# A change to a kernel

A Trainium2 kernel in Tile for eight cores. Each change is traced through the code before it is run; then its result is given, and at the end why.

## The inputs

From the reference program:

~~~python
kernel_name = 'mk_conv_seq_d1_conv_nhwc96_23ea7d'
~~~

The reference program's inputs, by name, type and shape, before any split over the cores:

~~~text
x: bfloat16 [4, 256, 256, 96]
L0_conv_ln1_g: bfloat16 [96]
L0_conv_ln1_b: bfloat16 [96]
L0_conv_wq: bfloat16 [96, 3, 32]
L0_conv_bq: bfloat16 [3, 32]
L0_conv_wk: bfloat16 [96, 3, 32]
L0_conv_bk: bfloat16 [3, 32]
L0_conv_wv: bfloat16 [96, 3, 32]
L0_conv_bv: bfloat16 [3, 32]
L0_conv_wo: bfloat16 [3, 32, 96]
L0_conv_bo: bfloat16 [96]
L0_conv_ln2_g: bfloat16 [96]
L0_conv_ln2_b: bfloat16 [96]
L0_conv_w1: bfloat16 [96, 384]
L0_conv_b1: bfloat16 [384]
L0_conv_w2: bfloat16 [384, 96]
L0_conv_b2: bfloat16 [96]
~~~

## The kernel

This version passes the check below.

~~~python
from concourse import bass, mybir
from concourse.libnrt import PhysicalAddress, get_dma_mask_from_physical, logical_to_physical_core_id
BF = mybir.dt.bfloat16
F32 = mybir.dt.float32
E = mybir.EngineType
ACTF = mybir.ActivationFunctionType
OP = mybir.AluOpType
NG = 16
NSG = 8
GR = 9
NSEM = GR + 2 * (NG - GR) + NG - GR - 2 + 1
GW = 8
EPS = 1e-6
SAFE = (1e-30, 1e30)
def input_shard_spec():
    return {}
def top(g):
    return 8 * g + 4 if g < GW else 8 * g - 4
def core_phys(arm, r):
    base = arm.logical - arm.logical % 8
    return logical_to_physical_core_id(base + r, arm.node_id_4, trn_type="TRN2")
def kernel(tc, ins, outs):
    nc = tc.nc
    x = ins["x"]
    out = outs[0]
    staging = nc.dram_tensor("staging", [8, NG, 8, 256, 96], BF, kind="Internal").ap()
    me0 = nc.sync.partition_id()
    base = me0 * 128
    wrap = (me0 // 2) * 256 + (1 - me0 % 2) * 128
    xf = x.rearrange("b y c k -> (b y) c k")
    pe, act, dve, pool, sp = nc.tensor, nc.scalar, nc.vector, nc.gpsimd, nc.sync
    def inp(name):
        return ins["L0_conv_" + name]
    with (
        tc.sbuf_pool(name="const", bufs=1) as cst,
        tc.sbuf_pool(name="work", bufs=2) as wk,
        tc.sbuf_pool(name="small", bufs=3) as sm,
    ):
        G = [dict() for _ in range(NG + 1)]
        def load(t, q0, q1, row0):
            n = q1 - q0
            rows = xf[bass.ds(row0, 2 * n)]
            if n == 4:
                main = rows[:, 4:252, :].rearrange("(q r) (w c) k -> r w q (c k)", r=2, c=8)
                for r in range(2):
                    sp.dma_start(out=t[0:124, r * 768 : (r + 1) * 768], in_=main[r])
            else:
                main = rows[:, 4:252, :].rearrange("(q r) (w c) k -> q w r (c k)", r=2, c=8)
                tv = t[:].rearrange("(w q) (r f) -> q w r f", q=4, r=2)
                for q in range(n):
                    sp.dma_start(out=tv[q0 + q, 0:31], in_=main[q])
            te = t[124 + q0 : 124 + q1].rearrange("q (r f) -> q r f", r=2)
            sp.dma_start(out=te[:, :, 0:384], in_=rows[:, 252:256, :].rearrange("(q r) c k -> q r (c k)", r=2))
            sp.dma_start(out=te[:, :, 384:768], in_=rows[:, 0:4, :].rearrange("(q r) c k -> q r (c k)", r=2))
        def loadx(g):
            t = G[g]["x"] = wk.tile([128, 1536], BF, name="x", bufs=13)
            if g != GW:
                load(t, 0, 4, base + top(g))
            else:
                load(t, 0, 2, base + 124)
                load(t, 2, 4, wrap)
        loadx(0)
        ident = cst.tile([128, 128], BF, name="ident")
        dve.memset(ident[:], 1.0)
        pool.affine_select(
            out=ident[:], in_=ident[:], pattern=[[-1, 128]], compare_op=OP.is_equal,
            fill=0.0, base=0, channel_multiplier=1,
        )
        wq = cst.tile([97, 96], BF, name="wq")
        wk_ = cst.tile([97, 96], BF, name="wk")
        wv = cst.tile([97, 96], BF, name="wv")
        wo = cst.tile([97, 96], BF, name="wo")
        w1 = cst.tile([97, 384], BF, name="w1")
        w2 = cst.tile([128, 3, 96], BF, name="w2")
        with tc.psum_pool(name="psetup", bufs=2) as pps:
            for ln, items in (
                ("ln1", (("wq", "bq", wq, 96), ("wk", "bk", wk_, 96), ("wv", "bv", wv, 96))),
                ("ln2", (("w1", "b1", w1, 384),)),
            ):
                gam = cst.tile([96, 1], BF, name=ln + "g")
                gs = cst.tile([96, 1], F32, name=ln + "gs")
                bet = cst.tile([96, 97], BF, name=ln + "b")
                act.dma_start(out=gam[:], in_=inp(ln + "_g").rearrange("(c o) -> c o", o=1))
                dve.memset(bet[:], 0.0)
                act.dma_start(out=bet[:, 96:97], in_=inp(ln + "_b").rearrange("(c o) -> c o", o=1))
                dve.tensor_scalar(out=gs[:], in0=gam[:], scalar1=96.0 ** 0.5, scalar2=None, op0=OP.mult)
                for wn, bn, dst, n in items:
                    raw = cst.tile([96, n], BF, name="raw_" + wn)
                    braw = cst.tile([97, n], BF, name="raw_" + bn)
                    wsrc, bsrc = inp(wn), inp(bn)
                    if len(wsrc.shape) == 3:
                        wsrc = wsrc.rearrange("c h d -> c (h d)")
                        bsrc = bsrc.rearrange("h d -> (h d)")
                    sp.dma_start(out=raw[:], in_=wsrc[:])
                    pool.dma_start(out=braw[96:97], in_=bsrc.rearrange("(o c) -> o c", o=1))
                    pb = pps.tile([97, 384], F32, name="pb")
                    pe.matmul(pb[:, 0:n], lhsT=bet[:], rhs=raw[:], start=True, stop=True)
                    dve.tensor_scalar(out=dst[0:96], in0=raw[:], scalar1=gs[:], scalar2=None, op0=OP.mult)
                    dve.tensor_tensor(out=dst[96:97], in0=pb[96:97, 0:n], in1=braw[96:97], op=OP.add)
        loadx(1)
        act.dma_start(out=wo[0:96], in_=inp("wo").rearrange("h d c -> (h d) c"))
        act.dma_start(out=wo[96:97], in_=inp("bo").rearrange("(o c) -> o c", o=1))
        act.dma_start(out=w2[:], in_=inp("w2").rearrange("(m p) c -> p m c", p=128))
        b2bc = cst.tile([128, 96], BF, name="b2bc")
        act.dma_start(out=b2bc[:], in_=inp("b2").rearrange("(o c) -> o c", o=1).broadcast_to([128, 96]))
        for g in range(2, 4):
            loadx(g)
        eps = cst.tile([128, 1], F32, name="eps")
        dve.memset(eps[:], 96.0 * EPS)
        expo = cst.tile([128, 8], F32, name="expo")
        dve.memset(expo[:], -0.5)
        uTs = [cst.tile([97, 2048], BF, name=f"uT{i}") for i in range(2)]
        OTs = [cst.tile([97, 2048], BF, name=f"OT{i}") for i in range(2)]
        hTs = [cst.tile([97, 2048], BF, name=f"hT{i}") for i in range(2)]
        ones = cst.tile([128, 1], F32, name="ones")
        dve.memset(ones[:], 1.0)
        flags = cst.tile([1, 8], F32, name="flags")
        dve.memset(flags[:], 0.0)
        RX = [cst.tile([128, 7, 1536], BF, name=f"rx{k}") for k in range(2)]
        RI = cst.tile([128, 4 * NG + 4, 12], F32, name="RI")
        Vs = [cst.tile([128, 16, 3, 33], BF, name=f"V{i}") for i in range(3)]
        dve.memset(uTs[0][96:97], 1.0)
        for t in (uTs[1], *OTs, *hTs):
            pool.dma_start(out=t[96:97], in_=uTs[0][96:97])
        for t in Vs:
            pool.memset(t[:, :, :, 32:33], 1.0)
        pps = tc.psum_pool(name="ps", bufs=2)
        ps = pps.__enter__()
        ccm = tc.collective(replica_groups=[list(range(8))], shared_outs=[staging[:], flags[:], *(t[:] for t in RX)], sems=NSEM)
        cc = ccm.__enter__()
        cc.wait_entry_barrier(synchronizes=[staging[:], flags[:], *(t[:] for t in RX)])
        T = {}
        def bn(key, src, j0=0, j1=16):
            def run(g):
                if (g // 2, key) not in T:
                    T[g // 2, key] = sm.tile([128, 32, 3], F32, name="st", bufs=6)
                st = G[g][key] = T[g // 2, key][:, g % 2 * 16 : g % 2 * 16 + 16]
                t = G[g][src]
                for j in range(j0, j1, 2):
                    dve.bn_stats(
                        out=st[:, j : j + 2, :].rearrange("p t s -> p (t s)"),
                        in_=t[:, j * 96 : (j + 2) * 96].rearrange("p (t c) -> p c t", t=2),
                    )
            return run
        def rstd(g, key, n):
            st = T[g // 2, key][:, g % 2 * 16 : g % 2 * 16 + 16 * n]
            ln = sm.tile([128, 32], F32, name="ln", bufs=4)
            rs = sm.tile([128, 32], F32, name="rs", bufs=6)
            act.activation(out=ln[:, 0 : 16 * n], in_=st[:, :, 2], func=ACTF.Ln, bias=eps[:])
            act.activation(out=rs[:, 0 : 16 * n], in_=ln[:, 0 : 16 * n], func=ACTF.Exp, scale=-0.5)
            for k in range(n):
                G[g + k][key + "rs"] = rs[:, 16 * k : 16 * k + 16]
        def RP(g, a):
            if a == 0:
                G[g]["st2rs"] = sm.tile([128, 32], F32, name="rs", bufs=6)
            rs = G[g]["st2rs"][:, 8 * a : 8 * a + 8]
            pool.tensor_scalar(out=rs, in0=G[g]["st2"][:, 8 * a : 8 * a + 8, 2], scalar1=96.0 * EPS, scalar2=None, op0=OP.add)
            pool.tensor_tensor(out=rs, in0=rs, in1=expo[:], op=OP.pow)
        def P2h(g, a, eng):
            if a == 0:
                G[g]["h2"] = wk.tile([128, 1536], BF, name="h2", bufs=2)
                G[g]["xc"] = wk.tile([128, 1536], BF, name="xc", bufs=2)
            sl = slice(8 * a, 8 * a + 8)
            w3, c3, d3 = (G[g][k][:].rearrange("p (j c) -> p j c", j=16)[:, sl] for k in ("win1", "xc", "h2"))
            mean = G[g]["st2"][:, sl, 1].unsqueeze(2).broadcast_to([128, 8, 96])
            scale = G[g]["st2rs"][:, sl].unsqueeze(2).broadcast_to([128, 8, 96])
            eng.tensor_tensor(out=c3, in0=w3, in1=mean, op=OP.subtract)
            eng.tensor_tensor(out=d3, in0=c3, in1=scale, op=OP.mult)
        def apply(g, key, src, dst, bufs, parts):
            st, rs = G[g][key], G[g][key + "rs"]
            d = G[g][dst] = wk.tile([128, 1536], BF, name=dst, bufs=bufs)
            xc = wk.tile([128, 1536], BF, name="xc", bufs=2)
            s3 = G[g][src][:].rearrange("p (j c) -> p j c", j=16)
            c3 = xc[:].rearrange("p (j c) -> p j c", j=16)
            d3 = d[:].rearrange("p (j c) -> p j c", j=16)
            for eng, j0, j1 in parts:
                n = j1 - j0
                mean = st[:, j0:j1, 1].unsqueeze(2).broadcast_to([128, n, 96])
                scale = rs[:, j0:j1].unsqueeze(2).broadcast_to([128, n, 96])
                eng.tensor_tensor(out=c3[:, j0:j1], in0=s3[:, j0:j1], in1=mean, op=OP.subtract)
                eng.tensor_tensor(out=d3[:, j0:j1], in0=c3[:, j0:j1], in1=scale, op=OP.mult)
        whole = [(pool, 0, 16)]
        shared = [(dve, 0, 8), (pool, 8, 16)]
        alone = [(dve, 0, 8), (dve, 8, 16)]
        def R1(g, n=1):
            rstd(g, "st1", n)
        def R2(g, n=1):
            rstd(g, "st2", n)
        def P1(g, parts=whole):
            apply(g, "st1", "x", "u", 3, parts)
        def P2(g, parts=whole):
            apply(g, "st2", "win1", "h2", 2, parts)
        def transpose_in(src, dT, a, by_window):
            tp = ps.tile([128, 1024], BF, name="a", bufs=5)
            for j in range(8):
                pe.transpose(tp[0:96, j * 128 : (j + 1) * 128], src[:, (8 * a + j) * 96 : (8 * a + j + 1) * 96], ident[:])
            if by_window:
                dv = dT[0:96].rearrange("c (w j q) -> c w j q", w=32, j=16)
                dve.tensor_copy(out=dv[:, :, 8 * a : 8 * a + 8], in_=tp[0:96].rearrange("c (j w q) -> c w j q", j=8, w=32))
            else:
                dve.tensor_copy(out=dT[0:96, a * 1024 : (a + 1) * 1024], in_=tp[0:96])
        def UT(g, a):
            transpose_in(G[g]["u"], uTs[g % 2], a, True)
        def HT(g, a):
            transpose_in(G[g]["h2"], hTs[g % 2], a, False)
        def QK(g, a, kdve=False):
            uT = uTs[g % 2]
            if a == 0:
                G[g]["qT"] = wk.tile([96, 2048], BF, name="qT", bufs=3)
                G[g]["kT"] = wk.tile([96, 2048], BF, name="kT", bufs=3)
            for w, dT in ((wq, G[g]["qT"]), (wk_, G[g]["kT"])):
                pq = ps.tile([128, 512], F32, name="a", bufs=5)
                pe.matmul(pq[0:96], lhsT=w[:], rhs=uT[:, a * 512 : (a + 1) * 512], start=True, stop=True)
                if kdve and w is wk_:
                    dve.tensor_copy(out=dT[:, a * 512 : (a + 1) * 512], in_=pq[0:96])
                else:
                    act.copy(out=dT[:, a * 512 : (a + 1) * 512], in_=pq[0:96])
        def VV(g, a):
            uT, V = uTs[g % 2], Vs[g % 3]
            pv = ps.tile([128, 512], F32, name="a", bufs=5)
            for k in range(4):
                p = a * 4 + k
                pe.matmul(pv[:, k * 96 : (k + 1) * 96], lhsT=uT[:, p * 128 : (p + 1) * 128], rhs=wv[:], start=True, stop=True)
            act.copy(
                out=V[:, a * 4 : (a + 1) * 4, :, 0:32],
                in_=pv[:, 0:384].rearrange("t (k h d) -> t k h d", k=4, h=3),
            )
        def S(g, hh, by_head=False):
            qT, kT = G[g]["qT"], G[g]["kT"]
            qv = qT[:].rearrange("c (h p a t) -> c h a p t", h=2, p=8, a=2)
            kv = kT[:].rearrange("c (h p a t) -> c h a p t", h=2, p=8, a=2)
            sb = G[g]["S", hh] = [ps.tile([128, 512], F32, name="s", bufs=3) for _ in range(3)]
            order = [(p, a, h) for p in range(8) for a in range(2) for h in range(3)]
            if by_head:
                order.sort(key=lambda o: o[2])
            for p, a, h in order:
                hs = slice(32 * h, 32 * h + 32)
                pe.matmul(
                    sb[h][64 * a : 64 * a + 64, p * 64 : (p + 1) * 64],
                    lhsT=kv[hs, hh, a, p], rhs=qv[hs, hh, a, p], start=True, stop=True,
                )
        def EX(g, hh):
            pts = G[g]["P", hh] = []
            for h in range(3):
                pt = wk.tile([128, 512], BF, name=f"pt{h}", bufs=2)
                act.activation(out=pt[:], in_=G[g]["S", hh][h][:], func=ACTF.Exp, scale=32.0 ** -0.5)
                pts.append(pt)
        def AV(g, hh):
            V, PT = Vs[g % 3], G[g]["P", hh]
            O = G[g]["O", hh] = [ps.tile([128, 4, 3, 33], F32, name="a", bufs=5) for _ in range(2)]
            for s in range(4):
                for h in range(3):
                    for k in range(2):
                        for a in range(2):
                            p = 2 * s + k
                            rows = slice(64 * a, 64 * a + 64)
                            pe.matmul(
                                O[a][64 * k : 64 * k + 64, s, h, :],
                                lhsT=PT[h][rows, p * 64 : (p + 1) * 64], rhs=V[rows, hh * 8 + p, h, :],
                                start=True, stop=True,
                            )
        def NORM(g, hh):
            O = G[g]["O", hh]
            for a in range(2):
                ri = RI[:, 4 * g + 2 * hh + a]
                dve.reciprocal(out=ri, in_=O[a][:].rearrange("p s h e -> p (s h) e")[:, :, 32])
                o = G[g]["ob", hh, a] = wk.tile([128, 4, 96], BF, name="ob", bufs=6)
                dve.tensor_tensor(
                    out=o[:].rearrange("p s (h d) -> p (s h) d", h=3),
                    in0=O[a][:].rearrange("p s h e -> p (s h) e")[:, :, 0:32],
                    in1=ri.unsqueeze(2).broadcast_to([128, 12, 32]), op=OP.mult,
                )
        def OTt(g, hh, copy=None):
            ov = OTs[g % 2][0:96].rearrange("c (j h w q) -> c h w j q", j=16, h=2, w=16, q=4)
            tp = ps.tile([128, 1024], BF, name="a", bufs=5)
            tv = tp[0:96].rearrange("c (s k a t) -> c s a k t", s=4, k=2, a=2)
            for a in range(2):
                for s in range(4):
                    pe.transpose(tv[:, s, a], G[g]["ob", hh, a][:, s], ident[:])
            (copy or dve.tensor_copy)(out=ov[:, hh], in_=tp[0:96].rearrange("c (w j q) -> c w j q", w=16, j=16))
        def WO(g, b):
            if b == 0:
                G[g]["win1"] = wk.tile([128, 1536], BF, name="win1", bufs=3)
            pw = ps.tile([128, 512], F32, name="a", bufs=5)
            for k in range(4):
                j = 4 * b + k
                pe.matmul(pw[:, k * 96 : (k + 1) * 96], lhsT=OTs[g % 2][:, j * 128 : (j + 1) * 128], rhs=wo[:], start=True, stop=True)
            cs = slice(b * 384, (b + 1) * 384)
            dve.tensor_tensor(out=G[g]["win1"][:, cs], in0=pw[:, 0:384], in1=G[g]["x"][:, cs], op=OP.add)
        def W1B(g):
            pool.tensor_tensor(
                out=G[g]["x"][:].rearrange("p (j c) -> p j c", j=16), in0=G[g]["win1"][:].rearrange("p (j c) -> p j c", j=16),
                in1=b2bc[:].unsqueeze(1).broadcast_to([128, 16, 96]), op=OP.add,
            )
        def UP(g, b):
            phs = G[g]["ph", b] = []
            for m in range(3):
                ph = ps.tile([128, 512], F32, name="s", bufs=3)
                pe.matmul(ph[:], lhsT=w1[:, m * 128 : (m + 1) * 128], rhs=hTs[g % 2][:, b * 512 : (b + 1) * 512], start=True, stop=True)
                phs.append(ph)
        def GE(g, b):
            gts = G[g]["gt", b] = []
            for m in range(3):
                gt = wk.tile([128, 512], BF, name=f"gt{m}", bufs=3)
                act.activation(out=gt[:], in_=G[g]["ph", b][m][:], func=ACTF.Gelu)
                gts.append(gt)
        def DN(g, b):
            gts = G[g]["gt", b]
            py = ps.tile([128, 512], F32, name="a", bufs=5)
            for k in range(4):
                for m in range(3):
                    pe.matmul(py[:, k * 96 : (k + 1) * 96], lhsT=gts[m][:, k * 128 : (k + 1) * 128], rhs=w2[:, m], start=m == 0, stop=m == 2)
            cs = slice(b * 384, (b + 1) * 384)
            dve.tensor_tensor(out=G[g]["x"][:, cs], in0=py[:, 0:384], in1=G[g]["x"][:, cs], op=OP.add)
        flat = out.rearrange("b y c k -> (b y) c k")
        def own(t, q0, q1, rows):
            if q1 - q0 == 4:
                main = rows[:, 4:252, :].rearrange("(q r) (w c) k -> r w q (c k)", r=2, c=8)
                for r in range(2):
                    sp.dma_start(out=main[r], in_=t[0:124, r * 768 : (r + 1) * 768])
            else:
                main = rows[:, 4:252, :].rearrange("(q r) (w c) k -> q w r (c k)", r=2, c=8)
                tv = t[:].rearrange("(w q) (r f) -> q w r f", q=4, r=2)
                for q in range(q1 - q0):
                    sp.dma_start(out=main[q], in_=tv[q0 + q, 0:31])
            te = t[124 + q0 : 124 + q1].rearrange("q (r f) -> q r f", r=2)
            sp.dma_start(out=rows[:, 252:256, :].rearrange("(q r) c k -> q r (c k)", r=2), in_=te[:, :, 0:384])
            sp.dma_start(out=rows[:, 0:4, :].rearrange("(q r) c k -> q r (c k)", r=2), in_=te[:, :, 384:768])
        halves = flat.rearrange("(r y) c k -> r y c k", r=8)
        SEM = {}
        def ship(g):
            t = G[g]["x"]
            sem = SEM.setdefault(g, len(SEM))
            for arm in tc.SwitchCoreId([E.Pool, E.SP], n=128):
                me = arm.logical % 8
                dst = PhysicalAddress.from_phys(core_phys(arm, 0))
                if me:
                    cc.remote_dma(
                        staging[me, g].rearrange("(q r) (w c) k -> w q r (c k)", r=2, c=8), t[:],
                        remote_sem=cc.sems[sem], pid=dst.pnc, routing_id=dst.rid,
                        dma_engine_mask=get_dma_mask_from_physical(int(arm), dst.phys),
                    )
                    continue
                n = sum(bin(get_dma_mask_from_physical(core_phys(arm, k), int(arm))).count("1") for k in range(1, 8))
                y = top(g)
                if g != GW:
                    own(t, 0, 4, flat[y : y + 8])
                else:
                    own(t, 0, 2, flat[124:128])
                    own(t, 2, 4, flat[128:132])
                cc.wait_inc(cc.sems[sem], n, acquire=[staging[1:8, g]])
                st = staging[:, g]
                for dcols, scols in ((slice(4, 256), slice(0, 252)), (slice(0, 4), slice(252, 256))):
                    if g != GW:
                        sp.dma_start(out=halves[1:8, y : y + 8, dcols], in_=st[1:8, :, scols])
                    else:
                        sp.dma_start(out=halves[1:8, 124:128, dcols], in_=st[1:8, 0:4, scols])
                        sp.dma_start(out=halves[0:8:2, 0:4, dcols], in_=st[1:8:2, 4:8, scols])
                        sp.dma_start(out=halves[3:8:2, 0:4, dcols], in_=st[2:8:2, 4:8, scols])
        FREE = {}
        def free(g):
            k = SEM.setdefault(("free", g), len(SEM))
            word = cc.remote_sem_update_broadcast(cc.sems[k], release=[RX[g % 2][:]]).ins
            FREE[g] = k, word.remote_sem_inc()
        def ship_half(g, r):
            t, rx = G[g]["x"], RX[g % 2]
            sem = SEM.setdefault((g, r), len(SEM))
            if r == 0 and g >= GR + 2:
                k, inc = FREE[g]
                cc.wait_inc(cc.sems[k], inc, acquire=[t[:]], block_collective=True)
            rs = slice(r * 768, (r + 1) * 768)
            for arm in tc.SwitchCoreId([E.Pool, E.SP], n=128):
                me = arm.logical % 8
                dst = PhysicalAddress.from_phys(core_phys(arm, 0))
                if me:
                    cc.remote_dma(
                        rx[:, me - 1, rs], t[:, rs], remote_sem=cc.sems[sem], pid=dst.pnc, routing_id=dst.rid,
                        dma_engine_mask=get_dma_mask_from_physical(int(arm), dst.phys),
                    )
                    continue
                n = sum(bin(get_dma_mask_from_physical(core_phys(arm, k), int(arm))).count("1") for k in range(1, 8))
                y = top(g)
                to = halves[:, y : y + 8].rearrange("n (q r) c k -> r q n c k", r=2)[r]
                main = to[:, :, 4:252, :].rearrange("q n (w c) k -> q w n (c k)", c=8)
                sp.dma_start(out=main[:, :, 0].rearrange("q w f -> w q f"), in_=t[0:124, rs])
                if r:
                    te = t[124:128].rearrange("q (r f) -> q r f", r=2)
                    rows = halves[0, y : y + 8].rearrange("(q r) c k -> q r c k", r=2)
                    sp.dma_start(out=rows[:, :, 252:256, :].rearrange("q r c k -> q r (c k)"), in_=te[:, :, 0:384])
                    sp.dma_start(out=rows[:, :, 0:4, :].rearrange("q r c k -> q r (c k)"), in_=te[:, :, 384:768])
                cc.wait_inc(cc.sems[sem], n, acquire=[rx[:, :, rs]])
                rv = rx[0:124].rearrange("(w q) n f -> q w n f", q=4)
                for q in range(4):
                    sp.dma_start(out=main[q, :, 1:8], in_=rv[q, :, :, rs])
                sp.dma_start(out=to[:, 1:8, 252:256, :].rearrange("q n c k -> q n (c k)"), in_=rx[124:128, :, r * 768 : r * 768 + 384])
                sp.dma_start(out=to[:, 1:8, 0:4, :].rearrange("q n c k -> q n (c k)"), in_=rx[124:128, :, r * 768 + 384 : (r + 1) * 768])
        def check():
            ri = RI[:, 0 : 4 * NG].rearrange("p a b -> p (a b)")
            lo = wk.tile([128, 1536], BF, name="u", bufs=3)[:, 0 : 48 * NG]
            ok = wk.tile([128, 1536], BF, name="u", bufs=3)[:, 0 : 48 * NG]
            cnt = cst.tile([128, 1], F32, name="cnt")
            T["cnt"] = cnt
            dve.tensor_scalar(out=lo, in0=ri, scalar1=SAFE[0], scalar2=None, op0=OP.is_ge)
            dve.scalar_tensor_tensor(out=ok, in0=ri, scalar=SAFE[1], in1=lo, op0=OP.is_le, op1=OP.mult)
            dve.tensor_reduce(out=cnt[:], in_=ok, axis=mybir.AxisListType.X, op=OP.add)
        def report():
            cnt = T["cnt"]
            bad = cst.tile([1, 1], F32, name="bad")
            tot = ps.tile([128, 512], F32, name="a", bufs=5)
            pe.matmul(tot[0:1, 0:1], lhsT=cnt[:], rhs=ones[:], start=True, stop=True)
            dve.tensor_scalar(out=bad[:], in0=tot[0:1, 0:1], scalar1=-1.0, scalar2=128.0 * 48 * NG, op0=OP.mult, op1=OP.add)
            for arm in tc.SwitchCoreId([E.Pool], n=128):
                me = arm.logical % 8
                dst = PhysicalAddress.from_phys(core_phys(arm, 0))
                if me:
                    cc.remote_dma(
                        flags[0:1, me : me + 1], bad[:], remote_sem=cc.sems[NSEM - 1], pid=dst.pnc, routing_id=dst.rid,
                        dma_engine_mask=get_dma_mask_from_physical(int(arm), dst.phys),
                    )
                else:
                    pool.tensor_copy(out=flags[0:1, 0:1], in_=bad[:])
        def verdict():
            for arm in tc.SwitchCoreId([E.Pool], n=128):
                if arm.logical % 8 == 0:
                    n = sum(bin(get_dma_mask_from_physical(core_phys(arm, r), int(arm))).count("1") for r in range(1, 8))
                    cc.wait_inc(cc.sems[NSEM - 1], n, acquire=[flags[:]])
            tot = cst.tile([1, 1], F32, name="bad_all")
            toti = cst.tile([1, 1], mybir.dt.int32, name="bad_int")
            dve.tensor_reduce(out=tot[:], in_=flags[:], axis=mybir.AxisListType.X, op=OP.add)
            dve.tensor_scalar(out=toti[:], in0=tot[:], scalar1=1.0, scalar2=None, op0=OP.min)
            return toti
        def scores_max(g, hh):
            qT, kT = G[g]["qT"], G[g]["kT"]
            qv = qT[:].rearrange("c (h p a t) -> c h a p t", h=2, p=8, a=2)
            kv = kT[:].rearrange("c (h p a t) -> c h a p t", h=2, p=8, a=2)
            pts = G[g]["P", hh] = []
            for h in range(3):
                hs = slice(32 * h, 32 * h + 32)
                sq = ps.tile([128, 512], F32, name="s", bufs=3)
                for p in range(8):
                    for a in range(2):
                        pe.matmul(
                            sq[64 * a : 64 * a + 64, p * 64 : (p + 1) * 64],
                            lhsT=qv[hs, hh, a, p], rhs=kv[hs, hh, a, p], start=True, stop=True,
                        )
                s3 = sq[:].rearrange("q (p k) -> q p k", p=8)
                mx = sm.tile([128, 8], F32, name="mx", bufs=1)
                dve.tensor_reduce(out=mx[:], in_=s3, axis=mybir.AxisListType.X, op=OP.max)
                d = wk.tile([128, 512], F32, name="smax", bufs=1)
                dve.tensor_tensor(
                    out=d[:].rearrange("q (p k) -> q p k", p=8), in0=s3,
                    in1=mx[:].unsqueeze(2).broadcast_to([128, 8, 64]), op=OP.subtract,
                )
                e = wk.tile([128, 512], BF, name="gt0", bufs=3)
                act.activation(out=e[:], in_=d[:], func=ACTF.Exp, scale=32.0 ** -0.5)
                pt = wk.tile([128, 512], BF, name=f"pt{h}", bufs=2)
                for a in range(2):
                    tp = ps.tile([128, 1024], BF, name="a", bufs=5)
                    rows = slice(64 * a, 64 * a + 64)
                    for p in range(8):
                        pe.transpose(tp[rows, p * 64 : (p + 1) * 64], e[rows, p * 64 : (p + 1) * 64], ident[rows, rows])
                    dve.tensor_copy(out=pt[rows], in_=tp[rows, 0:512])
                pts.append(pt)
        def redo():
            g = NG
            with tc.For_i(0, 4, 1) as b, tc.For_i(0, 32, 1) as r:
                r0 = b * 256 + r * 8 + 4
                r1 = b * 256 + (r * 8 + 8) % 256
                t = G[g]["x"] = wk.tile([128, 1536], BF, name="x", bufs=13)
                load(t, 0, 2, r0)
                load(t, 2, 4, r1)
                T.pop((g // 2, "st1"), None)
                T.pop((g // 2, "st2"), None)
                for f in BN1:
                    f(g)
                R1(g)
                P1(g)
                for a in range(2):
                    UT(g, a)
                for a in range(4):
                    QK(g, a)
                    VV(g, a)
                for hh in range(2):
                    scores_max(g, hh)
                    AV(g, hh)
                    NORM(g, hh)
                    OTt(g, hh)
                for a in range(4):
                    WO(g, a)
                for f in BN2:
                    f(g)
                R2(g)
                P2(g)
                W1B(g)
                for a in range(2):
                    HT(g, a)
                for a in range(4):
                    UP(g, a)
                    GE(g, a)
                    DN(g, a)
                own(t, 0, 2, flat[bass.ds(r0, 4)])
                own(t, 2, 4, flat[bass.ds(r1, 4)])
        BN1 = [bn("st1", "x", 4 * k, 4 * k + 4) for k in range(4)]
        BN2 = [bn("st2", "win1", 4 * k, 4 * k + 4) for k in range(4)]
        def live(f, g, *args):
            if 0 <= g < NG:
                f(g, *args)
        def run(steps):
            for f, *args in steps:
                live(f, *args)
        def bn1(g):
            for f in BN1:
                live(f, g)
        def bn2(g):
            for f in BN2:
                live(f, g)
        with tc.manual_schedule(engines={E.PE, E.Activation, E.DVE, E.Pool}):
            act.preload_act_table_set("natural_log_exp_and_others")
            run([
                (bn1, 0), (R1, 0), (P1, 0, shared), (bn1, 1), (UT, 0, 0), (UT, 0, 1), (R1, 1), (P1, 1, shared),
                (QK, 0, 0), (VV, 0, 0), (QK, 0, 1), (VV, 0, 1), (S, 0, 0), (bn1, 2), (bn1, 3),
            ])
            for g in range(4, 8):
                loadx(g)
            run([
                (EX, 0, 0), (R1, 2), (P1, 2), (QK, 0, 2), (VV, 0, 2), (QK, 0, 3), (VV, 0, 3), (UT, 1, 0), (UT, 1, 1),
                (AV, 0, 0), (S, 0, 1), (NORM, 0, 0),
                (EX, 0, 1), (R1, 3), (P1, 3), (bn1, 4), (QK, 1, 0), (VV, 1, 0), (AV, 0, 1), (NORM, 0, 1),
                (QK, 1, 1), (VV, 1, 1), (S, 1, 0), (QK, 1, 2), (VV, 1, 2),
                (EX, 1, 0), (R1, 4), (P1, 4), (OTt, 0, 0), (UT, 2, 0), (UT, 2, 1), (QK, 1, 3), (VV, 1, 3),
                (AV, 1, 0), (S, 1, 1), (NORM, 1, 0), (OTt, 0, 1), (bn1, 5),
                (EX, 1, 1), (QK, 2, 0), (VV, 2, 0), (QK, 2, 1), (VV, 2, 1), (AV, 1, 1), (NORM, 1, 1), (WO, 0, 0), (WO, 0, 1),
                (QK, 2, 2), (VV, 2, 2), (QK, 2, 3), (VV, 2, 3), (WO, 0, 2), (WO, 0, 3), (W1B, 0), (S, 2, 0), (R1, 5), (P1, 5),
                (OTt, 1, 0), (OTt, 1, 1), (UT, 3, 0), (UT, 3, 1), (bn2, 0), (WO, 1, 0), (WO, 1, 1), (QK, 3, 0), (VV, 3, 0),
                (WO, 1, 2), (WO, 1, 3), (W1B, 1), (QK, 3, 1), (VV, 3, 1), (bn2, 1), (QK, 3, 2), (VV, 3, 2),
                (QK, 3, 3), (VV, 3, 3), (UT, 4, 0), (UT, 4, 1), (bn1, 6), (bn1, 7),
            ])
            for g in (8, 9):
                loadx(g)
            tail = []
            for i in range(1, NSG - 1):
                g0, g1 = 2 * i, 2 * i + 1
                p0, p1 = g0 - 2, g0 - 1
                n0, n1 = g0 + 2, g0 + 3
                f0, f1 = g0 + 4, g0 + 5
                m0, m1 = g0 + 6, g0 + 7
                late = i == NSG - 2
                act.preload_act_table_set("natural_log_exp_and_others")
                for t in range(4):
                    g, hh = (g0, g0, g1, g1)[t], t % 2
                    live(EX, g, hh)
                    if t == 0:
                        run([(R2, p0, 2), (P2, p0)])
                    run([(QK, n0, t), (VV, n0, t)])
                    if t == 0:
                        run([(UT, n1, 0), (UT, n1, 1), (P2, p1)])
                        run(tail)
                    elif t == 1 and f0 < NG:
                        run([(R1, f0, 2), (P1, f0)])
                    elif t == 2:
                        run([(P1, f1), (HT, p0, 0)])
                    elif t == 3:
                        run([(HT, p0, 1), (UP, p0, 0)])
                    for f in BN1[2 * (t % 2) : 2 * (t % 2) + 2]:
                        live(f, (m0, m1)[t // 2])
                    live(AV, g, hh)
                    if t < 3:
                        live(S, (g0, g1, g1)[t], (t + 1) % 2)
                    if t in (1, 2):
                        live(OTt, g0, t - 1)
                    if t == 3 and late:
                        run([(WO, g0, b) for b in range(4)])
                    live(NORM, g, hh)
                if late:
                    bn2(g0)
                for g in (m0 + 2, m1 + 2):
                    live(loadx, g)
                fills = [
                    [(WO, g0, 0), (WO, g0, 1), (OTt, g1, 0), (QK, n1, 0)],
                    [(WO, g0, 2), (WO, g0, 3), (W1B, g0), (OTt, g1, 1), (VV, n1, 0)],
                    [(BN2[0], g0), (BN2[1], g0), (QK, n1, 1), (HT, p1, 0)],
                    [(WO, g1, 0), (VV, n1, 1), (HT, p1, 1), (WO, g1, 1), (BN2[2], g0), (BN2[3], g0)],
                    [(WO, g1, 2), (QK, n1, 2), (WO, g1, 3), (W1B, g1)],
                    [(BN2[0], g1), (BN2[1], g1), (VV, n1, 2), (UT, f0, 0)],
                    [(BN2[2], g1), (BN2[3], g1), (QK, n1, 3), (UT, f0, 1)],
                    [(VV, n1, 3)],
                    [], [], [], [], [], [],
                ]
                blocks = [(p, b) for p in (p0, p1) for b in range(4)]
                if late:
                    blocks += [(g0, b) for b in range(4)] + [(g1, b) for b in range(2)]
                    done = [(WO, g0, b) for b in range(4)] + [(f, g0) for f in (W1B, *BN2)] + [(W1B, g1)]
                    fills = [[e for e in f if e not in done] for f in fills]
                    fills[1] += [(RP, g0, 0), (RP, g0, 1)]
                    fills[3] += [(P2h, g0, 0, pool), (P2h, g0, 1, pool)]
                    fills[5] += [(W1B, g0), (free, p1)]
                    fills[6] += [(HT, g0, 0)]
                    fills[7] += [(HT, g0, 1), (RP, g1, 0), (RP, g1, 1)]
                    fills[8] += [(P2h, g1, 0, dve), (P2h, g1, 1, pool)]
                    fills[9] += [(HT, g1, 0), (W1B, g1), (free, g0)]
                    fills[10] += [(HT, g1, 1)]
                    fills[13] += [(free, g1)]
                for k in range(len(blocks)):
                    live(GE, *blocks[k])
                    if k >= 2:
                        live(DN, *blocks[k - 2])
                    if p0 < GR:
                        if k == 5:
                            ship(p0)
                    elif k >= 3 and k % 2:
                        g, b = blocks[k - 2]
                        ship_half(g, b // 2)
                    if k >= 7 and k < len(blocks) - 1:
                        live(UP, *blocks[k + 1])
                    run(fills[k])
                    if k < 7:
                        live(UP, *blocks[k + 1])
                live(S, n0, 0)
                tail = [(DN, p1, 2), (DN, p1, 3)] + ([(ship, p1)] if p1 < GR else [(ship_half, p1, 0), (ship_half, p1, 1)])
            p1, g0, g1 = range(NG - 3, NG)
            act.preload_act_table_set("natural_log_exp_and_others")
            run([
                (EX, g0, 0), (DN, p1, 0), (DN, p1, 1), (ship_half, p1, 0), (S, g0, 1, True), (AV, g0, 0), (NORM, g0, 0),
                (EX, g0, 1), (S, g1, 0, True), (AV, g0, 1), (OTt, g0, 0), (NORM, g0, 1),
                (EX, g1, 0), (S, g1, 1, True),
                (EX, g1, 1), (UP, p1, 2), (OTt, g0, 1), (AV, g1, 0), (WO, g0, 0), (WO, g0, 1), (BN2[0], g0), (BN2[1], g0), (RP, g0, 0),
                (GE, p1, 2), (UP, p1, 3), (WO, g0, 2), (WO, g0, 3), (BN2[2], g0), (BN2[3], g0), (RP, g0, 1),
                (GE, p1, 3), (NORM, g1, 0), (P2h, g0, 0, dve), (P2h, g0, 1, pool), (AV, g1, 1), (OTt, g1, 0, act.copy), (DN, p1, 2), (DN, p1, 3),
                (HT, g0, 0), (UP, g0, 0), (NORM, g1, 1), (ship_half, p1, 1), (W1B, g0), (free, g0),
                (HT, g0, 1), (GE, g0, 0), (UP, g0, 1), (OTt, g1, 1),
                (WO, g1, 0), (WO, g1, 1), (BN2[0], g1), (BN2[1], g1), (RP, g1, 0),
                (GE, g0, 1), (DN, g0, 0), (UP, g0, 2), (WO, g1, 2), (WO, g1, 3), (BN2[2], g1), (BN2[3], g1), (RP, g1, 1),
                (GE, g0, 2), (DN, g0, 1), (ship_half, g0, 0), (UP, g0, 3), (P2h, g1, 0, dve), (P2h, g1, 1, pool), (W1B, g1),
                (GE, g0, 3), (DN, g0, 2), (DN, g0, 3), (ship_half, g0, 1), (HT, g1, 0), (UP, g1, 0),
                (GE, g1, 0), (HT, g1, 1), (UP, g1, 1),
            ])
            check()
            run([(GE, g1, 1), (DN, g1, 0), (UP, g1, 2)])
            report()
            run([
                (free, g1), (GE, g1, 2), (DN, g1, 1), (ship_half, g1, 0), (UP, g1, 3),
                (GE, g1, 3), (DN, g1, 2), (DN, g1, 3), (ship_half, g1, 1),
            ])
        toti = verdict()
        ccm.__exit__(None, None, None)
        bad = nc.values_load(toti[0:1, 0:1], min_val=0, max_val=1)
        with tc.If(bad > 0):
            redo()
        pps.__exit__(None, None, None)
~~~

## The check

Each version is built for the chip and then run in the instruction-level simulator with its race detector on. The run must end, and the outputs must be finite and agree with the reference within bounds. A version can fail by a data race, a semaphore race, a deadlock, NaN or inf, wrong values, a read of memory that it has not written, or a refusal by the build. The simulator fills memory that was never written with NaN and refuses most reads of bytes that still belong to an earlier tile. Tile gives a tile its slot at its first write; tiles of one tag take their slots in the order in which the code first writes them, while other ready work may be reordered; a deadlock over slots is found when the kernel is built.

## Change 1, to the kernel above

~~~diff
--- before.py
+++ after.py
@@ -546,12 +546,12 @@
                 m0, m1 = g0 + 6, g0 + 7
                 late = i == NSG - 2
                 act.preload_act_table_set("natural_log_exp_and_others")
-                for t in range(4):
-                    g, hh = (g0, g0, g1, g1)[t], t % 2
+                slots = [(g, hh) for g in ((g0, g1, n0) if late else (g0, g1)) for hh in range(2)]
+                for t, (g, hh) in enumerate(slots):
                     live(EX, g, hh)
                     if t == 0:
                         run([(R2, p0, 2), (P2, p0)])
-                    run([(QK, n0, t), (VV, n0, t)])
+                    run([(QK, n0, t), (VV, n0, t)] if t < 4 else [(QK, n1, t - 4), (VV, n1, t - 4)])
                     if t == 0:
                         run([(UT, n1, 0), (UT, n1, 1), (P2, p1)])
                         run(tail)
@@ -560,19 +560,23 @@
                     elif t == 2:
                         run([(P1, f1), (HT, p0, 0)])
                     elif t == 3:
-                        run([(HT, p0, 1), (UP, p0, 0)])
+                        run([(HT, p0, 1)])
+                    if t == len(slots) - 1:
+                        run([(UP, p0, 0)])
                     for f in BN1[2 * (t % 2) : 2 * (t % 2) + 2]:
-                        live(f, (m0, m1)[t // 2])
+                        live(f, (m0, m1, NG)[t // 2])
                     live(AV, g, hh)
-                    if t < 3:
-                        live(S, (g0, g1, g1)[t], (t + 1) % 2)
+                    if t < len(slots) - 1:
+                        live(S, *slots[t + 1])
                     if t in (1, 2):
                         live(OTt, g0, t - 1)
                     if t == 3 and late:
                         run([(WO, g0, b) for b in range(4)])
                     live(NORM, g, hh)
-                if late:
-                    bn2(g0)
+                    if t >= 4:
+                        live(OTt, g1, t - 4)
+                    if t == 4:
+                        bn2(g0)
                 for g in (m0 + 2, m1 + 2):
                     live(loadx, g)
                 fills = [
@@ -589,17 +593,22 @@
                 blocks = [(p, b) for p in (p0, p1) for b in range(4)]
                 if late:
                     blocks += [(g0, b) for b in range(4)] + [(g1, b) for b in range(2)]
-                    done = [(WO, g0, b) for b in range(4)] + [(f, g0) for f in (W1B, *BN2)] + [(W1B, g1)]
-                    fills = [[e for e in f if e not in done] for f in fills]
-                    fills[1] += [(RP, g0, 0), (RP, g0, 1)]
-                    fills[3] += [(P2h, g0, 0, pool), (P2h, g0, 1, pool)]
-                    fills[5] += [(W1B, g0), (free, p1)]
-                    fills[6] += [(HT, g0, 0)]
-                    fills[7] += [(HT, g0, 1), (RP, g1, 0), (RP, g1, 1)]
-                    fills[8] += [(P2h, g1, 0, dve), (P2h, g1, 1, pool)]
-                    fills[9] += [(HT, g1, 0), (W1B, g1), (free, g0)]
-                    fills[10] += [(HT, g1, 1)]
-                    fills[13] += [(free, g1)]
+                    fills = [
+                        [(RP, g0, 0), (RP, g0, 1), (WO, g1, 0), (OTt, n0, 0)],
+                        [(WO, g1, 1), (OTt, n0, 1)],
+                        [(WO, g1, 2), (HT, p1, 0)],
+                        [(WO, g1, 3), (HT, p1, 1), (P2h, g0, 0, pool), (P2h, g0, 1, pool), (QK, n1, 2)],
+                        [(BN2[0], g1), (BN2[1], g1), (VV, n1, 2)],
+                        [(BN2[2], g1), (BN2[3], g1), (W1B, g0), (free, p1), (QK, n1, 3), (RP, g1, 0), (RP, g1, 1)],
+                        [(HT, g0, 0), (VV, n1, 3), (WO, n0, 0), (WO, n0, 1)],
+                        [(HT, g0, 1), (WO, n0, 2)],
+                        [(P2h, g1, 0, dve), (P2h, g1, 1, pool), (WO, n0, 3)],
+                        [(HT, g1, 0), (W1B, g1), (free, g0), (BN2[0], n0), (BN2[1], n0)],
+                        [(HT, g1, 1), (BN2[2], n0), (BN2[3], n0), (RP, n0, 0), (RP, n0, 1)],
+                        [(P2h, n0, 0, dve), (P2h, n0, 1, pool)],
+                        [(W1B, n0), (HT, n0, 0)],
+                        [(HT, n0, 1), (free, g1)],
+                    ]
                 for k in range(len(blocks)):
                     live(GE, *blocks[k])
                     if k >= 2:
@@ -615,24 +624,20 @@
                     run(fills[k])
                     if k < 7:
                         live(UP, *blocks[k + 1])
-                live(S, n0, 0)
+                live(S, n1 if late else n0, 0)
                 tail = [(DN, p1, 2), (DN, p1, 3)] + ([(ship, p1)] if p1 < GR else [(ship_half, p1, 0), (ship_half, p1, 1)])
             p1, g0, g1 = range(NG - 3, NG)
             act.preload_act_table_set("natural_log_exp_and_others")
             run([
-                (EX, g0, 0), (DN, p1, 0), (DN, p1, 1), (ship_half, p1, 0), (S, g0, 1, True), (AV, g0, 0), (NORM, g0, 0),
-                (EX, g0, 1), (S, g1, 0, True), (AV, g0, 1), (OTt, g0, 0), (NORM, g0, 1),
-                (EX, g1, 0), (S, g1, 1, True),
-                (EX, g1, 1), (UP, p1, 2), (OTt, g0, 1), (AV, g1, 0), (WO, g0, 0), (WO, g0, 1), (BN2[0], g0), (BN2[1], g0), (RP, g0, 0),
-                (GE, p1, 2), (UP, p1, 3), (WO, g0, 2), (WO, g0, 3), (BN2[2], g0), (BN2[3], g0), (RP, g0, 1),
-                (GE, p1, 3), (NORM, g1, 0), (P2h, g0, 0, dve), (P2h, g0, 1, pool), (AV, g1, 1), (OTt, g1, 0, act.copy), (DN, p1, 2), (DN, p1, 3),
-                (HT, g0, 0), (UP, g0, 0), (NORM, g1, 1), (ship_half, p1, 1), (W1B, g0), (free, g0),
-                (HT, g0, 1), (GE, g0, 0), (UP, g0, 1), (OTt, g1, 1),
-                (WO, g1, 0), (WO, g1, 1), (BN2[0], g1), (BN2[1], g1), (RP, g1, 0),
-                (GE, g0, 1), (DN, g0, 0), (UP, g0, 2), (WO, g1, 2), (WO, g1, 3), (BN2[2], g1), (BN2[3], g1), (RP, g1, 1),
-                (GE, g0, 2), (DN, g0, 1), (ship_half, g0, 0), (UP, g0, 3), (P2h, g1, 0, dve), (P2h, g1, 1, pool), (W1B, g1),
-                (GE, g0, 3), (DN, g0, 2), (DN, g0, 3), (ship_half, g0, 1), (HT, g1, 0), (UP, g1, 0),
-                (GE, g1, 0), (HT, g1, 1), (UP, g1, 1),
+                (EX, g1, 0), (DN, p1, 0), (DN, p1, 1), (ship_half, p1, 0), (S, g1, 1, True), (AV, g1, 0), (NORM, g1, 0),
+                (EX, g1, 1), (UP, p1, 2), (OTt, g1, 0), (AV, g1, 1), (NORM, g1, 1),
+                (GE, p1, 2), (UP, p1, 3), (OTt, g1, 1), (WO, g1, 0), (WO, g1, 1), (BN2[0], g1), (BN2[1], g1), (RP, g1, 0),
+                (GE, p1, 3), (DN, p1, 2), (UP, g0, 0), (WO, g1, 2), (WO, g1, 3), (BN2[2], g1), (BN2[3], g1), (RP, g1, 1),
+                (GE, g0, 0), (DN, p1, 3), (ship_half, p1, 1), (free, g0), (UP, g0, 1), (P2h, g1, 0, dve), (P2h, g1, 1, pool), (W1B, g1),
+                (GE, g0, 1), (DN, g0, 0), (UP, g0, 2),
+                (GE, g0, 2), (DN, g0, 1), (ship_half, g0, 0), (UP, g0, 3), (HT, g1, 0),
+                (GE, g0, 3), (DN, g0, 2), (UP, g1, 0), (HT, g1, 1),
+                (GE, g1, 0), (DN, g0, 3), (ship_half, g0, 1), (UP, g1, 1),
             ])
             check()
             run([(GE, g1, 1), (DN, g1, 0), (UP, g1, 2)])
~~~

### Trace

1. The diff, in order.
 - Hunk 1 makes `slots` of four (g, hh) pairs, or six when `late`, and adds `QK`/`VV` of n1 at t = 4, 5 (tags "a", "qT", "kT", `Vs`).
 - Hunk 2 moves `UP(p0,0)` to the last slot (tag "s"), takes `S` from `slots[t+1]`, and adds `OTt(g1, t-4)` (tags "ob", "a", `OTs`) and `bn2(g0)` at t = 4.
 - Hunk 3 rewrites the fourteen late `fills`, which now also carry group 14 through `HT`.
 - Hunk 4 ends the late trip with `S(n1,0)` and rewrites the final list for groups 13, 14, 15.

2. Trips i = 1..5. `slots` has four entries, so `S(*slots[t+1])` gives (g0,1), (g1,0), (g1,1), as before. `t == len(slots)-1` is t = 3, so `UP(p0,0)` follows `HT(p0,1)` as before. `(m0, m1, NG)[t // 2]` reaches index 1 at most. These trips are unchanged.

3. The late trip is i = 6: p0,p1 = 10,11; g0,g1 = 12,13; n0,n1 = 14,15; f0 = 16, which the test `f0 < NG` skips, while `live` drops `NG` at t = 4, 5. Are the scores of 14 complete before use? `S(14,0)` at t = 3 reads columns 0:1024, which `QK(14,0)` and `QK(14,1)` wrote at t = 0, 1. `S(14,1)` at t = 4 follows `QK(14,3)` at t = 3. `AV(14,0)` at t = 4 follows `VV(14,3)`.

4. Does `QK(15,0)` at t = 4 overrun a live "qT"? There are three slots: 12, 13, 14 hold them, and 15 takes that of 12, whose last reader `S(12,1)` is at t = 0. `VV(15,0)` writes `Vs[0]`, last read by `AV(12,1)` at t = 1. `UT(15,*)` filled `uTs[1]` at t = 0, after group 13's last reads in trip 5. Each reader precedes the new writer in program order, and the tile dependencies hold it.

5. Tag "ob" has six buffers, two per `NORM`. `NORM(13,1)` needs the slots of (12,0), freed by `OTt(12,0)` at t = 1. `NORM(14,0)` needs (12,1), freed at t = 2. `NORM(14,1)` at t = 5 needs (13,0): is that freed in time? `if t >= 4: live(OTt, g1, t - 4)` issues `OTt(13,0)` at t = 4, ahead of it. In the tail `NORM(15,0)` takes (13,1), freed by `OTt(13,1)` at t = 5, and `NORM(15,1)` takes (14,0), freed in fills[0]. No cycle.

6. Tag "s" has three banks, one `S` or one `UP` at a time. `S(14,1)` at t = 4 takes what `EX(14,0)` freed; `EX(14,1)` opens t = 5, and `UP(10,0)` comes after it. In the blocks each `UP` follows the preceding `GE`. At k = 13 no `UP` is issued, so `GE(13,1)` frees the three for `S(15,0)`. The tail alternates: EX(15,0), S(15,1), EX(15,1), UP(13,2), GE(13,2), UP(13,3), GE(13,3), UP(14,0), and so to UP(15,1), GE(15,1). Every taker follows its releaser.

7. Tag "a": t = 3 keeps `AV`, four `WO`, `NORM` as before. At t = 4, 5 the two `O` tiles are held only to `NORM`, and `OTt` comes after it. In the tail `OTt(15,0)` is copied out between `NORM(15,0)` and `NORM(15,1)` on VectorE, while at most one `tp` and two `O` are held of five.

8. "gt" has three buffers. `DN(blocks[k-2])` follows `GE(k)`, so three are held. In the tail `DN(13,0)` and `DN(13,1)` precede `GE(13,2)`; from then on `GE(14,0)` finds only (13,3) outstanding after `DN(13,2)`, `GE(15,0)` only (14,3).

9. Is group 13's attention output ready? `OTt(13,0/1)` write `OTs[1]` at t = 4, 5; `WO(13,0..3)` are in fills[0..3]. `OTt(14,*)` overwrite `OTs[0]` in fills[0], fills[1], after `WO(12,*)` at t = 3. `WO(14,*)` are in fills[6..8]. "win1" has three slots: 13 takes that of 10, 14 that of 11, both last read by `P2` at t = 0; 15 takes that of 12, last read by `W1B(12)` in fills[5].

10. Norm of the second half. `bn2(12)` at t = 4 precedes `RP(12,*)` in fills[0]. `BN2` of 13 is in fills[4] and, ahead of `RP(13,*)`, in fills[5]. `BN2` of 14 is in fills[9], [10] and `RP(14,*)` last in [10]. "h2" has two slots: h2(12) waits on `HT(10,1)` (t = 3), h2(13) on `HT(11,1)` (fills[3]), h2(14) on `HT(12,1)` (fills[7]), h2(15) on `HT(13,1)` (fills[10]); all earlier.

11. Does any `UP` outrun its `HT`? `UP(11,0)` runs after fills[3], `HT(11,0)` is in [2]. `UP(12,0)` at k = 7 comes before fills[7], but `HT(12,0)` is in [6]; `UP(12,2)` at k = 9, `HT(12,1)` in [7]. `UP(13,0)` at k = 11, `HT(13,0)` in [9]. `HT(14,0)` in fills[12] rewrites `hTs[0]` after `UP(12,3)` at k = 10. `HT(15,0)` in the tail rewrites `hTs[1]` after `UP(13,3)`. All hold.

12. `W1B` must come between `WO`/`x` and `DN`. `W1B(12)` fills[5], `DN(12,0)` k = 10. `W1B(13)` fills[9], `DN(13,0)` in the tail. `W1B(14)` fills[12], `W1B(15)` in the tail before `DN(15,0)`. None is missing and none is doubled.

13. Semaphores and cross-core waits. The order stays free(11) (fills[5]), ship_half(11,0) at k = 7, (11,1) at k = 9, free(12) in [9], (12,0) at k = 11, (12,1) and free(13) at k = 13, then (13,0), (13,1), free(14), (14,0), (14,1), free(15), (15,0), (15,1). Each `free(g)` follows `ship_half(g-2,1)` and precedes `ship_half(g,0)`, so `FREE[g]` exists and RX[g % 2] is not overwritten early. Keys: 9 + 14 + 5 = 28, and `NSEM` is 29, index 28 being the report's.

14. Could the blocking wait in ship_half(13,0), whose acquire covers all of `x`, trap VectorE in `DN(13,2)`? It needs every core's free(13), issued earlier everywhere, and the root's drain of ship_half(11,1). No later work of any core is needed. `P2h(15,0,dve)` waits on `RP(15,*)`, which Pool has before ship_half(13,1); that closes too.

15. ScalarE: late fills hold only Gelu and copies, since `RP` is on Pool; Exp returns after the preload. The Trainium skill's ScalarE page warns of a function absent from the active set, and says a back-end pass normally places the load. `check()` still follows `NORM(15,1)`, so all of `RI` is written. No tile grows, and engine operands are the old helpers' own.

16. No fault was found. The riskiest access is NORM(14,1) taking the "ob" slots of (13,0), closed by `live(OTt, g1, t - 4)` at t = 4; next is the `hTs[0]` rewrite at fills[12]. The forecast is a pass.

Verdict before the run: it passes the check (chance of passing: 88 in 100).

### Result

The version passed the check.

## Why change 1 passed

A near version deadlocked:

~~~text
concourse.bass_interp.DeadlockException: Deadlock detected!
Tile s_9453 (needed by I-9456, InstMatmult from kernel.py::238) is waiting for a slot of tag 's' (without tag= or offset=, a tile's tag is its name) of pool 'ps' (bufs=3); all of that tag's slots are held by s_9397, s_9399, s_9401.
If the tiles on a line above must be live at the same time, raise bufs= for their tag or give some of them another tag.
Core 0, ins I-9457, InstMatmult from kernel.py::238 deadlocked waiting for instruction I-9456, InstMatmult from kernel.py::238 to start in instruction I-9457
[cut]
~~~

From that version to this one:

~~~diff
--- before.py
+++ after.py
@@ -561,5 +561,7 @@
                         run([(P1, f1), (HT, p0, 0)])
                     elif t == 3:
-                        run([(HT, p0, 1), (UP, p0, 0)])
+                        run([(HT, p0, 1)])
+                    if t == len(slots) - 1:
+                        run([(UP, p0, 0)])
                     for f in BN1[2 * (t % 2) : 2 * (t % 2) + 2]:
                         live(f, (m0, m1, NG)[t // 2])
~~~

The easiest place to break is tag "s": `ps.tile([128, 512], F32, name="s", bufs=3)` has three slots, and one `S` or one `UP` takes all three. `UP`'s three are given back only by the `GE` of that block, `S`'s three only by the matching `EX`. PE and ScalarE both lie inside `tc.manual_schedule`, so each keeps the code's order.

In the late trip `slots` has six entries, and `if t < len(slots) - 1: live(S, *slots[t + 1])` now also issues `S(14,0)` at t = 3 and `S(14,1)` at t = 4. This version issues `UP(10,0)` under `if t == len(slots) - 1:`, at t = 5, after `EX(14,1)` has been issued and where no `S` follows before the blocks. `GE(10,0)` opens the blocks and frees the three.

The near version kept `run([(HT, p0, 1), (UP, p0, 0)])` at t = 3. There `UP(10,0)` took the three slots and `S(14,0)` then wanted them. They return only with `GE(10,0)`, which ScalarE has after `EX(14,0)`, and that needs `S(14,0)`: a cycle. The message's "all of that tag's slots are held by s_9397, s_9399, s_9401" fits those three `ph` tiles, and line 238, which it names for the waiting matmul, is the `pe.matmul` in `S`, so s_9453 is a score tile. The message does not name the groups, but `S(14,0)` is the first `S` that follows an `UP` with no `GE` between them. The slot count stands in the code and in the message, the refusal in the message.

On a chip. No chip run of this version is shown, and a pass in the simulator leaves that open.

The trace in hindsight. The forecast was right. Step 6 decided it: "`EX(14,1)` opens t = 5, and `UP(10,0)` comes after it" is exactly the order that the near version lacks. Step 16 put the "ob" slots of `NORM(14,1)` first; the near version's run shows that tag "s" was the place that one line could break. The pass settles, for the build, that the "ob", "a" and "gt" rotations of steps 5, 7 and 8 do not lock and, for the simulator, that the signal order of steps 13 and 14 does not hang. No step rested on left-out lines.

To carry over. When a software-pipelined loop under `tc.manual_schedule` gains trips for some iterations, check every step pinned to a fixed trip number that takes all slots of a shared PSUM tag: its releaser must come, in its engine's order, before anything that waits on the next taker of that tag.
